# A change to a kernel

A Trainium2 kernel in raw Bass. Each change is traced through the code before it is run; then its result is given, and at the end why.

## The inputs

From the reference program:

~~~python
kernel_name = 'mk_sandwich_d1_jaxref_r8_333c8b'
~~~

The reference program's inputs, by name, type and shape:

~~~text
L0_attn_hidden_states: float32 [2, 1024, 512]
L0_attn_Wq: float32 [512, 4096]
L0_attn_Wk: float32 [512, 1024]
L0_attn_Wv: float32 [512, 1024]
L0_attn_Wo: float32 [4096, 512]
L0_ffn_w1: float32 [1376, 512]
L0_ffn_w2: float32 [1376, 512]
L0_ffn_w3: float32 [512, 1376]
~~~

## The kernel

This version passes the check below. Parts that the changes do not touch are left out, as marked.

~~~python
from contextlib import ExitStack
import numpy as np
import concourse.bass as bass
from concourse import mybir
F32 = mybir.dt.float32
F16 = mybir.dt.float16
BF16 = mybir.dt.bfloat16
ALU = mybir.AluOpType
ACT = mybir.ActivationFunctionType
AX = mybir.AxisListType
P = 128
HID = 512
NC = HID // P
HEADS, KVH = 32, 8
GRP = HEADS // KVH
BATCH, SEQ, WIN = 2, 1024, 64
TILES = BATCH * SEQ // P
TPB = SEQ // P
STEP = 4
TURNS = KVH * TILES
STEPS = TURNS // STEP
FFN = 1376
FC = (FFN + P - 1) // P
FLAST = FFN - (FC - 1) * P
QW = GRP * P
KVW = 2 * P
WW = QW + KVW + HID
WSCALE = 256.0
HSCALE = 16.0
ATT_SCALE = float(P) ** -0.5
EPS = 1e-5
MASKED = -1e30
ARENA_BASE = 16512
ARENA = 229368 - 16512 - 24
BLK = 64
# ... lines 36 to 38 left out
NF4_MAX = 576
assert NF4_COLS == STEPS * NF4_PIECE + len(NF4_WIDE) * (NF4_MAX - NF4_PIECE)
PEEL = 4
LATE = 28
NF4_STEPS = (range(0, 2), range(2, 5), range(5, 10), range(10, 15))
CODE = np.array([-1.0, -0.6961928009986877, -0.5250730514526367, -0.39491748809814453,
# ... lines 45 to 47 left out
BOUND = ((CODE[:-1] + CODE[1:]) * np.float32(0.5)).astype(np.float32)
DELTA = (CODE[1:] - CODE[:-1]).astype(np.float32)
class Tile:
    def __init__(self, i, p):
        self.i, self.p = i, p
    def real(self):
        return not isinstance(self.i, int) or 0 <= STEP * self.i + self.p < TURNS
    def back(self, lag):
        q = self.p - lag
        return Tile(self.i + q // STEP, q % STEP) if q // STEP else Tile(self.i, q)
    def count(self):
        return self.i * STEP + (self.p + 1)
def number(t):
    return t.i * STEP + t.p if isinstance(t.i, int) else None
def jobs_for(t):
    return min(t.i + NC, STEPS) if isinstance(t.i, int) else t.i + NC
def width_of(i):
    return NF4_MAX if isinstance(i, int) and i in NF4_WIDE else NF4_PIECE
def wait_tile(eng, sem, t, back=0):
    v = t.count() - back
    if isinstance(v, int) and v <= 0:
        return
    eng.wait_ge(sem, v)
def turns(eng, turn):
    for i in range(PEEL):
        for p in range(STEP):
            turn(Tile(i, p))
    with eng.Fori(PEEL, LATE) as i:
        for p in range(STEP):
            turn(Tile(i, p))
    for i in range(LATE, STEPS):
        for p in range(STEP):
            turn(Tile(i, p))
def layer(nc, x, wq, wk, wv, wo, wf, cosc, sinc, winmask, causal, cumsum, identc, keepc, dq, out):
# ... lines 82 to 88 left out
    def piece_of(flat, i):
        if not isinstance(i, int) or i <= LATE:
            return flat[0:narrow].rearrange("(i p n) -> p i n", p=P, n=NF4_PIECE)[:, i, :]
        lo = narrow + sum(P * width_of(j) for j in range(LATE + 1, i))
        return flat[lo:lo + P * width_of(i)].rearrange("(p n) -> p n", p=P)
    with ExitStack() as whole:
        def sem(name):
            return whole.enter_context(nc.semaphore(name))
        whole.enter_context(nc.sbuf_tensor("arena", [P, ARENA // 4], F32))
        sizes = {F32: 4, F16: 2, BF16: 2}
        top = 0
        def place(name, shape, dt, off):
            return nc.alloc_sbuf_tensor_at(name, shape, dt, offset=ARENA_BASE + off, align_bytes=32)
        def sb(name, shape, dt=F32):
            nonlocal top
            off = top
            top += (int(np.prod(shape[1:])) * sizes[dt] + 31) // 32 * 32
            assert top <= ARENA
            at[name] = off
            return place(name, shape, dt, off)
        at = {}
        bank = [whole.enter_context(nc.psum_tensor(f"bank{j}", [P, 512], F32)) for j in range(8)]
# ... lines 111 to 200 left out
        names = """q_done kv_done small_done qrT_done at_done sc_done pt_done u_done qsT_done ktT_done o_done
# ... lines 202 to 205 left out
            x_st x_mv x_var x_ln x_rs x_shift x_norm x_turned x_hi x_lo zeroed id_in
            f_in f_maxd f_safed f_recd f_nrmd f_sd f_ad f_dqd f_out""".split()
        s = {n: sem("s_" + n) for n in names}
        x_in = [sem(f"x_in{g}") for g in range(TILES // STEP)]
# ... lines 210 to 218 left out
        def part_of(job, part):
            lo, hi = part_columns[part]
            if part == 3:
                first = isinstance(job, int) and job < NC
                return (o_raw[job] if first else raw_o[:]), lo, hi, s["wo_sc"], s["wo_hi"], s["wo_lo"], job + 1
            return (raw_qkv[:, lo:hi], lo, hi, s["wqk_sc"], s["wqk_hi"], s["wqk_lo"], job * 3 + (part + 1))
# ... lines 225 to 229 left out
        def x_tile_at(n):
            return n + 2 if n is not None and 2 <= n < TILES - 2 else None
        G, U, turn_bank, Y = bank[0], bank[1], bank[2:4], bank[4:8]
        LAST = TURNS - TILES
# ... lines 234 to 236 left out
        TURN_FROM = STEP
        tiles_of = lambda c: range(STEP + 2 * (c - TURN_FROM), STEP + 2 * (c - TURN_FROM) + 2)
        early = [(k, c) for c in range(2) for k in "gu"] + [("x", t) for t in range(STEP)]
        EARLY_TURN = LAST + 5
# ... lines 241 to 253 left out
        def item_at(n):
            return early[n - EARLY_TURN] if n is not None and 0 <= n - EARLY_TURN < len(early) else None
        def shown(item):
            kind, j = item
# ... lines 258 to 270 left out
        def rows_of(g, q):
            return rows[:].rearrange("p (g q) n -> p g q n", q=STEP)[:, g, q, :]
        def after(eng, sm, per, g, n):
            v = g * per + n
            if isinstance(v, int) and v <= 0:
                return
            eng.wait_ge(sm, v)
        last_turn = Tile(STEPS - 1, STEP - 1)
        block = whole.enter_context(nc.Block())
        @block.sync
        def _(sp):
            def load_x(g):
                ts = slice(g * STEP, (g + 1) * STEP)
                sp.dma_start(rows[:, ts, :], x_rows[:, ts, :]).then_inc(x_in[g], 16)
            def load_first(job):
                sp.dma_start(w_raw[job][:, 0:QW], wq_v[job, 0]).then_inc(w_raw_in[job], 16)
                sp.dma_start(w_raw[job][:, QW:QW + P], wk_v[job, 0]).then_inc(w_raw_in[job], 16)
                sp.dma_start(w_raw[job][:, QW + P:], wv_v[job, 0]).then_inc(w_raw_in[job], 16)
            def load_weights(c, k, job):
                sp.wait_ge(s["wqk_lo"], job * 3)
                sp.dma_start(raw_qkv[:, 0:QW], wq_v[c, k]).then_inc(s["raw_a"], 16)
                sp.dma_start(raw_qkv[:, QW:QW + P], wk_v[c, k]).then_inc(s["raw_a"], 16)
                sp.dma_start(raw_qkv[:, QW + P:], wv_v[c, k]).then_inc(s["raw_a"], 16)
                sp.wait_ge(s["wo_lo"], job)
                sp.dma_start(raw_o[:], wo_v[c, k]).then_inc(s["raw_b"], 16)
            def load_piece(i):
                if not (isinstance(i, int) and i == 0):
                    sp.wait_ge(s["f_nrmd"], i)
                sp.dma_start(f_raw[:, 0:width_of(i)], piece_of(wf, i)).then_inc(s["f_in"], 16)
            def store_piece(i):
                sp.wait_ge(s["f_dqd"], i + 1)
                sp.dma_start(piece_of(dq, i), f_dq[:, 0:width_of(i)]).then_inc(s["f_out"], 16)
            def load_residual(t):
                if t >= 2 * STEP:
                    sp.wait_ge(r["x1"], t - 2 * STEP + 1)
                sp.dma_start(xr[t % (2 * STEP)][:], x_rows[:, t, :]).then_inc(xr_in[t % (2 * STEP)], 16)
            def load_ffn(n):
                kind, j = jobs[n]
                m = width(j)
                if n >= 4:
                    sp.wait_ge(r["turned"], where[jobs[n - 4]] + 1)
                if kind == "w3":
                    sp.dma_start(wt[:, n % 4, 0:m * HID // P].rearrange("p (j n) -> p j n", n=m),
                                 w3_v[:, :, j * P:j * P + m]).then_inc(w_in[n % 4], 16)
                else:
                    row = "gu".index(kind) * FFN + j * P
                    sp.dma_start(wt[0:m, n % 4, :], w12_v[row:row + m, :]).then_inc(w_in[n % 4], 16)
# ... lines 318 to 335 left out
            with sp.Fori(1, KVH - 1) as k:
                for c in range(NC):
                    load_weights(c, k + 1, k * NC + (NC + c))
                    load_piece(k * NC + (c + 1))
                    store_piece(k * NC + (c - 1))
            for i in range(LATE, STEPS):
                if i + 1 < STEPS:
                    load_piece(i + 1)
                store_piece(i - 1)
                if i == LATE:
# ... lines 346 to 349 left out
                    for n in range(4):
                        load_ffn(n)
            store_piece(STEPS - 1)
            wait_tile(sp, s["wo_done"], last_turn)
            for t in range(STEP, 2 * STEP):
                load_residual(t)
            sp.wait_ge(s["f_out"], 16 * STEPS)
            for n in range(4, len(jobs)):
                load_ffn(n)
# ... lines 359 to 361 left out
            def group(g):
                for q in range(STEP):
                    after(sp, f["oa"] if q % 2 else f["o"], STEP // 2, g, q // 2 + 1)
                    out4 = out_rows.rearrange("p (g q) n -> p g q n", q=STEP)
                    sp.dma_start(out4[:, g, q, :], yo[:, q, :]).then_inc(f_out[q], 16)
# ... lines 367 to 372 left out
        def _(pool):
            nc.gpsimd.memset(vm[:], 0.0).then_inc(s["z_id"], 1)
            def rotate_q(t):
                r = t.p % 2
                wait_tile(pool, s["qrope_d"], t)
                nc.gpsimd.tensor_tensor(qc[:, r, :], qc[:, r, :], qs[:, r, :], ALU.add).then_inc(s["qrope_p"], 1)
            def rotate_k(t):
                r = t.p % 2
                wait_tile(pool, s["krope_d"], t)
                nc.gpsimd.tensor_tensor(kc[:, r, :], kc[:, r, :], ks[:, r, :], ALU.add).then_inc(s["krope_p"], 1)
            def softmax_q(t):
                r = t.p % 2
                wait_tile(pool, s["rq_d"], t)
                v = qe[:, r, :].rearrange("p (h n) -> p h n", h=GRP)
                nc.gpsimd.tensor_tensor(v, v, rq[:, r, :].unsqueeze(2).to_broadcast([P, GRP, P]),
                                        ALU.mult).then_inc(s["qn_p"], 1)
            def softmax_p(t):
                r = t.p % 2
                wait_tile(pool, s["rp_d"], t)
                v = pr[:, r, :].rearrange("p (h n) -> p h n", h=GRP)
                nc.gpsimd.tensor_tensor(v, v, rp[:, r, :].unsqueeze(2).to_broadcast([P, GRP, P]),
                                        ALU.mult).then_inc(s["pn_p"], 1)
            def split_low(job, part):
                src, lo, hi, _, high, low, n = part_of(job, part)
                pool.wait_ge(high, n - split_before(part))
                nc.gpsimd.tensor_tensor(wl[:, job % 8, lo:hi], src, wh[:, job % 8, lo:hi], ALU.subtract).then_inc(low, 1)
            def nf4_add(t):
                w = width_of(t.i)
                for k in NF4_STEPS[t.p]:
                    pool.wait_ge(s["f_sd"], t.i * 15 + (k + 1))
                    if k == 1:
                        if not (isinstance(t.i, int) and t.i == 0):
                            pool.wait_ge(s["f_dqd"], t.i)
                        nc.gpsimd.tensor_tensor(f_acc[:, 0:w], f_s[:, 0, 0:w], f_s[:, 1, 0:w], ALU.add)\
                            .then_inc(s["f_ad"], 1)
                    elif k > 1:
                        pool.wait_ge(s["f_ad"], t.i * 14 + (k - 1))
                        nc.gpsimd.tensor_tensor(f_acc[:, 0:w], f_acc[:, 0:w], f_s[:, k % 8, 0:w], ALU.add)\
                            .then_inc(s["f_ad"], 1)
            def residual(t):
                pool.wait_ge(xr_in[t % (2 * STEP)], 16 * (t // (2 * STEP) + 1))
                pool.wait_ge(r["z"], t + 1)
                nc.gpsimd.tensor_tensor(rows[:, t, :], rows[:, t, :], xr[t % (2 * STEP)][:], ALU.add).then_inc(r["x1"], 1)
            def turn(t):
                l1, n = t.back(1), number(t)
                if l1.real():
                    rotate_q(l1)
                rotate_k(t)
                if n == 0:
                    for job in range(NC):
                        split_low(job, 3)
                if l1.real():
                    softmax_q(l1)
                    nf4_add(l1)
                    softmax_p(l1)
                if n is not None and 0 <= n - LAST - 5 < STEP:
                    residual(n - LAST - 5)
                if not (isinstance(t.i, int) and t.i >= LATE):
                    split_low(t.i + NC, t.p)
                if n == TILES - 1:
                    pool.wait_ge(s["x_norm"], TILES)
                    nc.gpsimd.memset(acc[:, TILES - 3:TILES, :], 0.0).then_inc(s["zeroed"], 1)
# ... lines 435 to 439 left out
            def low_hidden(g, c):
                n = width(c)
                after(pool, f["hh"], FC, g, c + 1)
                after(pool, f["y"], FC, g, c - 1)
                nc.gpsimd.tensor_tensor(hl[0:n, c % 2, :], hf[0:n, c % 2, :], hh[0:n, c % 2, :], ALU.subtract)\
                    .then_inc(f["hl"], 1)
            def group(g):
                for c in range(FC):
                    low_hidden(g, c)
                    if isinstance(g, int) and 1 <= c <= TILES // STEP - 1:
                        for t in range(c * STEP, (c + 1) * STEP):
                            residual(t)
                for n, q in enumerate(range(1, STEP, 2)):
                    after(pool, f["za"], STEP // 2, g, n + 1)
                    nc.gpsimd.tensor_tensor(yo[:, q, :], yo[:, q, :], rows_of(g, q), ALU.add).then_inc(f["oa"], 1)
# ... lines 455 to 458 left out
        def _(act):
# ... lines 460 to 478 left out
            def head_mask(t):
                if t.p == 0:
                    nc.scalar.activation(win0[:], win[:, t.i % 2, 0:P], ACT.Copy).then_inc(s["head_mask"], 1)
# ... lines 482 to 493 left out
            def decays(t):
# ... lines 495 to 501 left out
                nc.scalar.activation(edT[:, r, :], SM[:, P:P + 130], ACT.Exp)
                if t.p == 0 and not (isinstance(t.i, int) and t.i == 0):
                    nc.scalar.activation(em[:, 0, :], SM[:, 2 * P:2 * P + 1], ACT.Exp,
                                         bias=keep[:].unsqueeze(2)[:, t.i % 2, :])
                nc.scalar.activation(ked, ked, ACT.Exp, scale=-1.0).then_inc(s["dec_ev"], 1)
            def copy_qrT(t):
                wait_tile(act, s["qrT_done"], t)
                wait_tile(act, s["sc_done"], t, 2)
                nc.scalar.activation(qrT[:, t.p % 2].rearrange("p b h n -> p h b n"),
                                     X0[:].rearrange("p (h b n) -> p h b n", h=GRP, b=2), ACT.Copy)\
                    .then_inc(s["qrT_ev"], 1)
            def p_exps(t):
                r = t.p % 2
                wait_tile(act, s["pmx_d"], t)
                wait_tile(act, s["pt_done"], t, 2)
                for j in range(GRP):
                    last = nc.scalar.activation(pr[:, r, j * P:(j + 1) * P], SC[:, j * P:(j + 1) * P], ACT.Exp,
                                                bias=pmx[:, r, j:j + 1], scale=-1.0,
                                                accum_out=psm[:, r, j:j + 1])
                last.then_inc(s["p_exp"], 1)
            def copy_pa(t):
                wait_tile(act, s["pt_done"], t)
                wait_tile(act, s["o_done"], t, 2)
                if number(t) == 0:
                    act.wait_ge(s["wo_lo"], NC)
                nc.scalar.activation(pa[:, t.p % 2, :], X1[:], ACT.Copy).then_inc(s["pa_ev"], 1)
            def copy_ktT(t):
                wait_tile(act, s["ktT_done"], t)
                nc.scalar.activation(ktT[:, t.p % 2, :], SM[:, 0:P], ACT.Copy).then_inc(s["ktT_ev"], 1)
            def split_high(i, job, part):
                src, lo, hi, scaled, high, _, n = part_of(job, part)
                first = isinstance(job, int) and job < NC
                if part == 0:
                    act.wait_ge(s["raw_a"], (job - (NC - 1)) * 48)
# ... lines 536 to 540 left out
                nc.scalar.activation(src, src, ACT.Copy, scale=WSCALE).then_inc(scaled, 1)
                if not (isinstance(i, int) and i <= 0):
                    act.wait_ge(s["q_done"] if part < 3 else s["wo_done"], i * STEP)
                act.wait_ge(scaled, n - split_before(part))
                nc.scalar.activation(wh[:, job % 8, lo:hi], src, ACT.Copy).then_inc(high, 1)
            def copy_o(t):
                wait_tile(act, s["o_done"], t)
                wait_tile(act, s["wo_done"], t, 2)
                nc.scalar.activation(oT[:, t.p % 2].rearrange("p h b n -> p b h n"),
                                     PO[:].rearrange("p (b h n) -> p b h n", b=2, h=GRP), ACT.Copy)\
                    .then_inc(s["oT_ev"], 1)
            def normalise_x(t):
                if t >= STEP:
                    act.wait_ge(s["x_turned"], t - STEP + 1)
                act.wait_ge(s["x_shift"], t // STEP + 1)
                nc.scalar.activation(xn[:, t % STEP, :], rows[:, t, :], ACT.Identity, scale=stats["x"][3][:, t:t + 1],
                                     bias=stats["x"][4][:, t:t + 1]).then_inc(s["x_norm"], 1)
            def x_high(t, tb):
                act.wait_ge(s["x_turned"], t + 1)
                nc.scalar.activation(xh[:, :, t, :], tb[:].rearrange("p (c n) -> p c n", c=NC),
                                     ACT.Copy).then_inc(s["x_hi"], 1)
            def normalise(kind, t):
                act.wait_ge(r[kind + "_shift"], t + 1 if t < STEP else STEP + 1)
                if kind == "new":
                    if t < STEP:
                        act.wait_ge(s["x_turned"], TILES)
                    else:
                        act.wait_ge(r["turned"], where[("x", t - STEP)] + 1)
                nc.scalar.activation(xn[:, t % STEP, :] if kind == "new" else rows[:, t, :], rows[:, t, :],
                                     ACT.Identity, scale=stats[kind][3][:, t:t + 1],
                                     bias=stats[kind][4][:, t:t + 1]).then_inc(r["xn" if kind == "new" else "z"], 1)
            def inverse_deviation(kind, var, ln, rs, ts, n):
                act.wait_ge(var, n)
                nc.scalar.activation(stats[kind][2][:, ts], stats[kind][2][:, ts], ACT.Ln).then_inc(ln, 1)
                act.wait_ge(ln, n)
                nc.scalar.activation(stats[kind][3][:, ts], stats[kind][2][:, ts], ACT.Exp, scale=-0.5).then_inc(rs, 1)
            def x_deviation(g):
                inverse_deviation("x", s["x_var"], s["x_ln"], s["x_rs"], slice(g * STEP, (g + 1) * STEP), g + 1)
            def tile_deviation(kind, t):
                inverse_deviation(kind, r[kind + "_var"], r[kind + "_ln"], r[kind + "_rs"], slice(t, t + 1), t + 1)
            def later_deviation(kind):
                act.wait_ge(r[kind + "_var"], STEP + TILES // STEP - 1)
                nc.scalar.activation(stats[kind][2][:, STEP:], stats[kind][2][:, STEP:], ACT.Sqrt).then_inc(r[kind + "_sd"], 1)
            def high(item):
                act.wait_ge(r["turned"], where[item] + 1)
                _, src, hi, _ = shown(item)
                nc.scalar.activation(hi, src, ACT.Copy, scale=1.0 if item[0] == "x" else WSCALE)\
                    .then_inc(r["high"], 1)
            def turn(t):
                l1, l2, l3, n = t.back(1), t.back(2), t.back(3), number(t)
                if l3.real():
                    copy_o(l3)
                if l1.real():
                    q_exps(l1)
                    decays(l1)
                    copy_qrT(l1)
                if n in (0, 3, 7):
                    x_deviation({0: 1, 3: 2, 7: 3}[n])
                if n is not None and 0 <= n - LAST - 4 < STEP:
                    tile_deviation("att", n - LAST - 4)
                if n is not None and 0 <= n - LAST - 7 < STEP:
                    tile_deviation("new", n - LAST - 7)
                k_exps(t)
                head_mask(t)
                if n == 0:
                    for job in range(NC):
                        split_high(0, job, 3)
                if l2.real():
                    copy_pa(l2)
                if x_tile_at(n):
                    x_high(x_tile_at(n), PW)
                if item_at(n):
                    high(item_at(n))
                if l1.real():
                    p_exps(l1)
                if not (isinstance(t.i, int) and t.i >= LATE):
                    split_high(t.i, t.i + NC, t.p)
                if n is not None and STEP <= n + 3 < TILES:
                    normalise_x(n + 3)
                if n is not None and 0 <= n - LAST - 5 < STEP:
                    normalise("att", n - LAST - 5)
                if n is not None and 0 <= n - LAST - 8 < STEP:
                    normalise("new", n - LAST - 8)
                if l1.real():
                    copy_ktT(l1)
            def first_high(job):
                act.wait_ge(w_raw_in[job], 48)
                nc.scalar.activation(wh[:, job, 0:QW + KVW], w_raw[job], ACT.Copy, scale=WSCALE).then_inc(s["w0_hi"], 1)
# ... lines 629 to 639 left out
            def silu(g, c):
                n = width(c)
                after(act, f["gate"], FC, g, c + 1)
                after(act, f["hf"], FC, g, c - 1)
                nc.scalar.activation(sg[0:n, c % 2, :], G[0:n, :], ACT.Silu, scale=1.0 / WSCALE).then_inc(f["sg"], 1)
            def high_hidden(g, c):
                n = width(c)
                after(act, f["hf"], FC, g, c + 1)
                after(act, f["y"], FC, g, c - 1)
                nc.scalar.activation(hh[0:n, c % 2, :], hf[0:n, c % 2, :], ACT.Copy).then_inc(f["hh"], 1)
            def finish(g):
                after(act, f["var"], 1, g, 1)
                nc.scalar.activation(ysd[:, :], ysd[:, :], ACT.Sqrt).then_inc(f["sd"], 1)
                after(act, f["shift"], 1, g, 1)
                for q in range(1, STEP, 2):
                    after(act, f_out[q], 16, g, 0)
                    nc.scalar.activation(yo[:, q, :], Y[q][:], ACT.Identity, scale=yrs[:, q:q + 1],
                                         bias=ysh[:, q:q + 1]).then_inc(f["za"], 1)
            l1, l2, l3 = last_turn, last_turn.back(1), last_turn.back(2)
            copy_o(l3)
            q_exps(l1)
            decays(l1)
            copy_qrT(l1)
            copy_pa(l2)
            p_exps(l1)
            copy_ktT(l1)
            copy_o(l2)
            copy_pa(l1)
            silu(0, 0)
            high_hidden(0, 0)
            copy_o(l1)
            silu(0, 1)
            for item in alone:
                high(item)
            high_hidden(0, 1)
            later_deviation("att")
            for t in range(STEP, 2 * STEP):
                normalise("att", t)
            for c in range(2, FC):
                for item in within[c][0:3]:
                    high(item)
                silu(0, c)
                for item in within[c][3:]:
                    high(item)
                high_hidden(0, c)
                if c < TILES // STEP:
                    for t in range(c * STEP, (c + 1) * STEP):
                        normalise("att", t)
                if c >= TURN_FROM:
                    if c == TURN_FROM:
                        later_deviation("new")
                    for t in tiles_of(c):
                        if t < TILES:
                            normalise("new", t)
            finish(0)
            with act.Fori(1, TILES // STEP) as g:
                for c in range(FC):
                    silu(g, c)
                    high_hidden(g, c)
                finish(g)
        @block.vector
        def _(dve):
            nc.vector.memset(sr[:], 0.0).then_inc(s["sr_d"], 1)
            nc.vector.memset(krT[:], 0.0).then_inc(s["z_id"], 1)
            cos_b = lambda t, n: cos[:, t.i % 2, t.p, :].unsqueeze(1).to_broadcast([P, n, P // 2])
            sin_b = lambda t, half, n: sin[:, t.i % 2, t.p, half, :].unsqueeze(1).to_broadcast([P, n, P // 2])
            def rope(t, src, n, dc, ds, done):
                s4 = src.rearrange("p (h a n) -> p h a n", h=n, a=2)
                d4 = ds.rearrange("p (h a n) -> p h a n", h=n, a=2)
                nc.vector.tensor_tensor(dc.rearrange("p (h n) -> p h n", n=P // 2),
                                        src.rearrange("p (h n) -> p h n", n=P // 2), cos_b(t, 2 * n), ALU.mult)
                nc.vector.tensor_tensor(d4[:, :, 0, :], s4[:, :, 1, :], sin_b(t, 0, n), ALU.mult)
                nc.vector.tensor_tensor(d4[:, :, 1, :], s4[:, :, 0, :], sin_b(t, 1, n), ALU.mult).then_inc(done, 1)
            def use_k(t):
                r = t.p % 2
                wait_tile(dve, s["kv_done"], t)
                nc.vector.tensor_reduce(kmx[:, r, :], PKV[:, 0:P], AX.X, ALU.max, negate=True).then_inc(s["kmx_d"], 1)
                nc.vector.tensor_scalar(kneg, PKV[:, 0:P], 0.0, 1.0 / WSCALE, ALU.min, ALU.mult)\
                    .then_inc(s["kneg_d"], 1)
                wait_tile(dve, s["small_done"], t, 2)
                rope(t, PKV[:, 0:P], 1, kc[:, r, :], ks[:, r, :], s["krope_d"])
            def log_decay(t):
                r = t.p % 2
                wait_tile(dve, s["l1_ev"], t)
                wait_tile(dve, s["kneg_d"], t)
                wait_tile(dve, s["small_done"], t, 2)
                nc.vector.tensor_tensor(gh[:, r, :], kneg, kabs[:, r, :], ALU.subtract)
                nc.vector.tensor_tensor(kneg, kneg, kabs[:, r, :], ALU.subtract).then_inc(s["g_d"], 1)
            def low_decay(t):
                r = t.p % 2
                wait_tile(dve, s["g_d"], t)
                nc.vector.tensor_tensor(gl[:, r, :], kneg, gh[:, r, :], ALU.subtract).then_inc(s["gl_d"], 1)
            def use_q(t):
                r = t.p % 2
                wait_tile(dve, s["q_done"], t)
                nc.vector.tensor_reduce(qmx[:, r, :], PQ[:].rearrange("p (h n) -> p h n", h=GRP), AX.X, ALU.max,
                                        negate=True).then_inc(s["qmx_d"], 1)
                wait_tile(dve, s["qrT_done"], t, 2)
                rope(t, PQ[:], GRP, qc[:, r, :], qs[:, r, :], s["qrope_d"])
            def gla_k(t):
                r = t.p % 2
                wait_tile(dve, s["ke_ev"], t)
                nc.vector.reciprocal(rks[:, r, :], ksum[:, r, :]).then_inc(s["rks_d"], 1)
                wait_tile(dve, s["rks_d"], t)
                wait_tile(dve, s["dec_ev"], t)
                wait_tile(dve, s["u_done"], t, 2)
                nc.vector.scalar_tensor_tensor(out=kt[:, r, :], in0=ke[:, r, :], scalar=rks[:, r, :], in1=ked,
                                               op0=ALU.mult, op1=ALU.mult).then_inc(s["kt_d"], 1)
            def gla_q(t):
                r = t.p % 2
                wait_tile(dve, s["qsT_done"], t)
                wait_tile(dve, s["dec_ev"], t)
                wait_tile(dve, s["o_done"], t, 2)
                if number(t) == 0:
                    dve.wait_ge(s["wo_lo"], NC)
                nc.vector.tensor_tensor(qtT[:, r].rearrange("p b h n -> p h b n"),
                                        X0[:].rearrange("p (h b n) -> p h b n", h=GRP, b=2),
                                        edT[:, r, 0:P].rearrange("p (b n) -> p b n", b=2).unsqueeze(1)
                                        .to_broadcast([P, GRP, 2, WIN]), ALU.mult)\
                    .then_inc(s["qt_d"], 1)
            def q_sums(t):
                r = t.p % 2
                wait_tile(dve, s["q_exp"], t)
                wait_tile(dve, s["qn_p"], t, 2)
                nc.vector.reciprocal(rq[:, r, :], qsum[:, r, :]).then_inc(s["rq_d"], 1)
            def p_max(t):
                r = t.p % 2
                wait_tile(dve, s["sc_done"], t)
                nc.vector.memset(pause[:], 0.0)
                for j in range(GRP):
                    sl = slice(j * P, (j + 1) * P)
                    mask = win[:, 1, sl] if t.p or j >= 2 else win0[:]
                    last = nc.vector.tensor_tensor_reduce(SC[:, sl], SC[:, sl], mask, -1.0, -MASKED, ALU.add,
                                                          ALU.min, pmx[:, r, j:j + 1])
                last.then_inc(s["pmx_d"], 1)
            def p_sums(t):
                r = t.p % 2
                wait_tile(dve, s["p_exp"], t)
                wait_tile(dve, s["pn_p"], t, 2)
                nc.vector.reciprocal(rp[:, r, :], psm[:, r, :]).then_inc(s["rp_d"], 1)
            def merge(t):
                wait_tile(dve, s["at_done"], t)
                wait_tile(dve, s["pn_p"], t)
                v = pr[:, t.p % 2, :]
                half = lambda a: a.rearrange("p (h n) -> p h n", h=GRP)[:, 0:2, 0:WIN]
                nc.vector.scalar_tensor_tensor(out=half(v), in0=half(X1[:]), scalar=0.0, in1=half(v),
                                               op0=ALU.max, op1=ALU.add)
                nc.vector.scalar_tensor_tensor(out=v[:, 2 * P:], in0=X1[:, 2 * P:], scalar=0.0, in1=v[:, 2 * P:],
                                               op0=ALU.max, op1=ALU.add).then_inc(s["pm_d"], 1)
            def state(t):
                r, nxt = t.p % 2, t.back(-1)
                wait_tile(dve, s["u_done"], t)
                nc.vector.tensor_tensor(su, SM[:, 0:P], sr[:, r, :], ALU.add).then_inc(s["su_d"], 1)
                if not nxt.real():
                    return
                wait_tile(dve, s["dec_ev"], nxt)
                scale = edT[:, 1 - r, P:P + 1]
                if nxt.p == 0:
                    scale = em[:, 0, :]
                wait_tile(dve, s["su_d"], t)
                nc.vector.tensor_scalar(sr[:, 1 - r, :], su, edT[:, r, P - 1:P], scale, ALU.mult, ALU.mult)\
                    .then_inc(s["sr_d"], 1)
            def add_out(t):
                wait_tile(dve, s["wo_done"], t)
                a = acc[:].rearrange("p (g q) n -> p g q n", q=STEP)[:, t_index(t), t.p, :]
                n = number(t)
                if n is not None and n < TILES - 3:
                    dve.wait_ge(s["x_norm"], n + 1)
                    nc.vector.tensor_copy(a, PW[:]).then_inc(s["acc_d"], 1)
                else:
                    nc.vector.tensor_tensor(a, PW[:], a, ALU.add).then_inc(s["acc_d"], 1)
            def nf4_blocks(i):
                w = width_of(i)
                dve.wait_ge(s["f_in"], i * 16 + 16)
                fmax = f_max[:, i % 2, 0:w // BLK]
                nc.vector.tensor_reduce(fmax, blocks(f_raw, w), AX.X, ALU.max, apply_absolute_value=True)\
                    .then_inc(s["f_maxd"], 1)
                dve.wait_ge(s["f_maxd"], i + 1)
                nc.vector.scalar_tensor_tensor(out=f_safe[:, 0:w // BLK], in0=fmax, scalar=0.0, in1=fmax,
                                               op0=ALU.is_equal, op1=ALU.add).then_inc(s["f_safed"], 1)
                dve.wait_ge(s["f_safed"], i + 1)
                nc.vector.reciprocal(f_rec[:, 0:w // BLK], f_safe[:, 0:w // BLK]).then_inc(s["f_recd"], 1)
            def nf4(t):
                i, w = t.i, width_of(t.i)
                if t.p == 0:
                    dve.wait_ge(s["f_recd"], i + 1)
                    nc.vector.tensor_tensor(blocks(f_nrm, w), blocks(f_raw, w),
                                            f_rec[:, 0:w // BLK].unsqueeze(2).to_broadcast([P, w // BLK, BLK]), ALU.mult)\
                        .then_inc(s["f_nrmd"], 1)
                    dve.wait_ge(s["f_nrmd"], i + 1)
                for k in NF4_STEPS[t.p]:
                    if k >= 8:
                        dve.wait_ge(s["f_ad"], i * 14 + max(k - 8, 1))
                    elif not (isinstance(i, int) and i == 0):
                        dve.wait_ge(s["f_ad"], i * 14 - (6 - k if k < 7 else 0))
                    nc.vector.tensor_scalar(f_s[:, k % 8, 0:w], f_nrm[:, 0:w], float(BOUND[k]), float(DELTA[k]),
                                            ALU.is_gt, ALU.mult).then_inc(s["f_sd"], 1)
            def nf4_end(i):
                w = width_of(i)
                dve.wait_ge(s["f_ad"], i * 14 + 14)
                if not (isinstance(i, int) and i == 0):
                    dve.wait_ge(s["f_out"], i * 16)
                nc.vector.scalar_tensor_tensor(
                    out=blocks(f_dq, w), in0=blocks(f_acc, w), scalar=float(CODE[0]),
                    in1=f_max[:, i % 2, 0:w // BLK].unsqueeze(2).to_broadcast([P, w // BLK, BLK]),
                    op0=ALU.add, op1=ALU.mult).then_inc(s["f_dqd"], 1)
            def variance(kind, sst, smv, svar, tiles, eps):
                st, mv, sd = stats[kind][0:3]
                for t in tiles:
                    if kind == "new":
                        dve.wait_ge(r["x1"], t + 1)
                    nc.vector.bn_stats(st[:, t, :], rows[:, t, :]).then_inc(sst, 1)
                for t in tiles:
                    dve.wait_ge(sst, t + 1)
                    nc.vector.bn_aggr(mv[:, t, :], st[:, t, :]).then_inc(smv, 1)
                ts = slice(tiles[0], tiles[-1] + 1)
                dve.wait_ge(smv, tiles[-1] + 1)
                nc.vector.tensor_scalar(sd[:, ts], mv[:, ts, 1], eps, None, ALU.add).then_inc(svar, 1)
            def shift(kind, rs_ready, n, ts, done):
                mv, _, rs, sh = stats[kind][1:5]
                dve.wait_ge(rs_ready, n)
                nc.vector.scalar_tensor_tensor(out=sh[:, ts], in0=mv[:, ts, 0], scalar=-1.0, in1=rs[:, ts],
                                               op0=ALU.mult, op1=ALU.mult).then_inc(done, 1)
            def x_statistics(g):
                dve.wait_ge(x_in[g], 16)
                variance("x", s["x_st"], s["x_mv"], s["x_var"], range(g * STEP, (g + 1) * STEP), EPS)
            def x_shift(g):
                shift("x", s["x_rs"], g + 1, slice(g * STEP, (g + 1) * STEP), s["x_shift"])
            def statistics(kind, tiles):
                variance(kind, r[kind + "_st"], r[kind + "_mv"], r[kind + "_var"], tiles,
                         EPS * WSCALE * WSCALE if kind == "att" else EPS)
            def tile_shift(kind, t):
                shift(kind, r[kind + "_rs"], t + 1, slice(t, t + 1), r[kind + "_shift"])
            def later_shift(kind):
                _, _, sd, rs, _ = stats[kind]
                dve.wait_ge(r[kind + "_sd"], 1)
                nc.vector.reciprocal(rs[:, STEP:], sd[:, STEP:]).then_inc(r[kind + "_rs"], 1)
                shift(kind, r[kind + "_rs"], STEP + 1, slice(STEP, TILES), r[kind + "_shift"])
            def x_low(t, tb):
                dve.wait_ge(s["x_hi"], t + 1)
                nc.vector.tensor_tensor(xl[:, :, t, :], tb[:].rearrange("p (c n) -> p c n", c=NC),
                                        xh[:, :, t, :], ALU.subtract).then_inc(s["x_lo"], 1)
            def low(item):
                dve.wait_ge(r["high"], where[item] + 1)
                _, src, hi, lo = shown(item)
                if item[0] == "x":
                    nc.vector.tensor_tensor(lo, src, hi, ALU.subtract).then_inc(r["low"], 1)
                else:
                    nc.vector.scalar_tensor_tensor(out=lo, in0=src, scalar=WSCALE, in1=hi,
                                                   op0=ALU.mult, op1=ALU.subtract).then_inc(r["low"], 1)
            def turn(t):
                l1, l2, l3, n = t.back(1), t.back(2), t.back(3), number(t)
                use_k(t)
                if l1.real():
                    q_sums(l1)
                if t.p == 1 and not (isinstance(t.i, int) and t.i == 0):
                    nf4_end(t.i - 1)
                if l1.real():
                    gla_k(l1)
                if l2.real():
                    merge(l2)
                if l3.real():
                    add_out(l3)
                if l2.real():
                    state(l2)
                if l1.real():
                    p_max(l1)
                log_decay(t)
                low_decay(t)
                if t.p:
                    nf4(t)
                elif isinstance(t.i, int) and t.i == 0:
                    nf4_blocks(0)
                if t.p == 1 and not (isinstance(t.i, int) and t.i == STEPS - 1):
                    nf4_blocks(t.i + 1)
                if x_tile_at(n):
                    x_low(x_tile_at(n), PW)
                if item_at(n):
                    low(item_at(n))
                if n is not None and 0 <= n - LAST - 3 < STEP:
                    statistics("att", range(n - LAST - 3, n - LAST - 2))
                if n is not None and 0 <= n - LAST - 4 < STEP:
                    tile_shift("att", n - LAST - 4)
                if n is not None and 0 <= n - LAST - 6 < STEP:
                    statistics("new", range(n - LAST - 6, n - LAST - 5))
                if n is not None and 0 <= n - LAST - 7 < STEP:
                    tile_shift("new", n - LAST - 7)
                if l1.real():
                    p_sums(l1)
                use_q(t)
                if l1.real():
                    gla_q(l1)
                if t.p == 0:
                    nf4(t)
                if n in (2, 6):
                    x_statistics({2: 2, 6: 3}[n])
                if n in (0, 4, 8):
                    x_shift({0: 1, 4: 2, 8: 3}[n])
                if n == TILES - 1:
                    dve.wait_ge(s["zeroed"], 1)
            def first_low(job):
                dve.wait_ge(s["w0_hi"], job + 1)
                nc.vector.scalar_tensor_tensor(out=wl[:, job, 0:QW + KVW], in0=w_raw[job], scalar=WSCALE,
                                               in1=wh[:, job, 0:QW + KVW], op0=ALU.mult, op1=ALU.subtract)\
                    .then_inc(s["wqk_lo"], 3)
            x_statistics(0)
            first_low(0)
            x_shift(0)
            first_low(1)
            for t in range(STEP):
                x_low(t, x_bank[t])
            first_low(2)
            first_low(3)
            dve.wait_ge(s["id_in"], 16)
            nc.vector.tensor_copy(identb[:], ident[:]).then_inc(s["z_id"], 1)
            dve.wait_ge(s["consts"], 96)
            nc.vector.tensor_copy(win[:].rearrange("p a n -> p (a n)"), stage[:, 0:1024]).then_inc(s["z_id"], 1)
            nc.vector.tensor_copy(cau[:], stage[:, 1024:1536]).then_inc(s["z_id"], 1)
            nc.vector.tensor_copy(cumh[:], cum[:]).then_inc(s["z_id"], 1)
            dve.wait_ge(s["z_id"], 6)
            x_statistics(1)
            turns(dve, turn)
            def hidden(g, c):
                n = width(c)
                after(dve, f["sg"], FC, g, c + 1)
                after(dve, f["up"], FC, g, c + 1)
                after(dve, f["hl"], FC, g, c - 1)
                nc.vector.scalar_tensor_tensor(out=hf[0:n, c % 2, :], in0=U[0:n, :],
                                               scalar=HSCALE / WSCALE, in1=sg[0:n, c % 2, :],
                                               op0=ALU.mult, op1=ALU.mult).then_inc(f["hf"], 1)
            def finish(g):
                for q in range(STEP):
                    if q < STEP - 1:
                        after(dve, f["yq"], STEP - 1, g, q + 1)
                    else:
                        after(dve, f["y"], FC, g, FC)
                    nc.vector.bn_stats(yst[:, q, :], Y[q][:]).then_inc(f["st"], 1)
                after(dve, f["st"], STEP, g, STEP)
                nc.vector.memset(ysd[:, :], 0.0)
                for q in range(STEP):
                    nc.vector.bn_aggr(ymv[:, q, :], yst[:, q, :]).then_inc(f["mv"], 1)
                after(dve, f["mv"], STEP, g, STEP)
                nc.vector.tensor_scalar(ysd[:, :], ymv[:, :, 1], EPS * (WSCALE * HSCALE) ** 2, None, ALU.add)\
                    .then_inc(f["var"], 1)
                after(dve, f["sd"], 1, g, 1)
                after(dve, f["za"], STEP // 2, g, 0)
                nc.vector.reciprocal(yrs[:, :], ysd[:, :]).then_inc(f["rs"], 1)
                after(dve, f["rs"], 1, g, 1)
                nc.vector.scalar_tensor_tensor(out=ysh[:, :], in0=ymv[:, :, 0], scalar=-1.0, in1=yrs[:, :],
                                               op0=ALU.mult, op1=ALU.mult).then_inc(f["shift"], 1)
                for n, q in enumerate(range(0, STEP, 2)):
                    after(dve, f_out[q], 16, g, 0)
                    nc.vector.tensor_scalar(yo[:, q, :], Y[q][:], ymv[:, q, 0:1], yrs[:, q:q + 1],
                                            ALU.subtract, ALU.mult).then_inc(f["z"], 1)
                for n, q in enumerate(range(0, STEP, 2)):
                    after(dve, f["z"], STEP // 2, g, n + 1)
                    nc.vector.tensor_tensor(yo[:, q, :], yo[:, q, :], rows_of(g, q), ALU.add).then_inc(f["o"], 1)
            later = lambda g: range(g * STEP, (g + 1) * STEP)
            l1, l2, l3 = last_turn, last_turn.back(1), last_turn.back(2)
            q_sums(l1)
            gla_k(l1)
            merge(l2)
            add_out(l3)
            state(l2)
            p_max(l1)
            p_sums(l1)
            gla_q(l1)
            merge(l1)
            add_out(l2)
            nf4_end(STEPS - 1)
            hidden(0, 0)
            add_out(l1)
            statistics("att", later(1))
            for item in alone:
                low(item)
            hidden(0, 1)
            statistics("att", later(2))
            statistics("att", later(3))
            later_shift("att")
            for c in range(2, FC):
                for item in within[c]:
                    low(item)
                hidden(0, c)
                if c <= TILES // STEP:
                    statistics("new", later(c - 1))
                if c == TURN_FROM:
                    later_shift("new")
            finish(0)
            with dve.Fori(1, TILES // STEP) as g:
                for c in range(FC):
                    hidden(g, c)
                finish(g)
        @block.tensor
        def _(pe):
            slot = lambda t: (t.i // NC) % 2 * NC
            def turn_x(t, tb):
                pe.wait_ge(s["x_norm"], t + 1)
                for c in range(NC):
                    last = nc.tensor.transpose(tb[:, c * P:(c + 1) * P], xn[:, t % STEP, c * P:(c + 1) * P], ident[:])
                last.then_inc(s["x_turned"], 1)
            def decays_and_krT(t):
                r = t.p % 2
                wait_tile(pe, s["gl_d"], t)
                wait_tile(pe, s["krope_p"], t)
                wait_tile(pe, s["ktT_ev"], t, 1)
                for g, start in ((gh, True), (gl, False)):
                    nc.tensor.matmul(SM[:, 0:P], cumh[:, 0:P], g[:, r, :], start=start, stop=not start)
                for g, start in ((gh, True), (gl, False)):
                    nc.tensor.matmul(SM[:, P:P + 130], g[:, r, :], cumh[:], start=start, stop=not start)
                nc.tensor.transpose(SM[:, 260:260 + P], kc[:, r, :], ident[:]).then_inc(s["small_done"], 1)
            def turn_q(t):
                r = t.p % 2
                wait_tile(pe, s["qrope_p"], t)
                wait_tile(pe, s["qt_d"], t, 1)
                for h in range(GRP):
                    last = nc.tensor.transpose(X0[:, h * P:(h + 1) * P], qc[:, r, h * P:(h + 1) * P], ident[:])
                last.then_inc(s["qrT_done"], 1)
            def gla_scores(t):
                r = t.p % 2
                wait_tile(pe, s["qt_d"], t)
                wait_tile(pe, s["ktT_ev"], t)
                wait_tile(pe, s["pa_ev"], t, 1)
                half = lambda a: a.rearrange("p (h n) -> p h n", h=GRP)[:, 0:2, 0:WIN]
                nc.tensor.matmul(half(X1[:]), identb[:], half(cau[:]), start=True, stop=False)
                nc.tensor.matmul(X1[:, 2 * P:], identb[:], cau[:, 2 * P:], start=False, stop=False)
                for b in range(2):
                    keys = (b + 1) * WIN
                    for hp in range(2):
                        j = 2 * b + hp
                        last = nc.tensor.matmul(X1[:, j * P:j * P + keys],
                                                qtT[:, r, b, 2 * hp:2 * hp + 2, :].rearrange("p h n -> p (h n)"),
                                                ktT[:, r, 0:keys], start=False, stop=(j == 3))
                last.then_inc(s["at_done"], 1)
            def project_out(t):
                if t.p == 0:
                    pe.wait_ge(s["wo_lo"], jobs_for(t))
                wait_tile(pe, s["oT_ev"], t)
                wait_tile(pe, s["acc_d"], t, 1)
                n = number(t)
                if n is not None and x_tile_at(n + 2):
                    pe.wait_ge(s["x_lo"], x_tile_at(n + 2) + 1)
                if n is not None and item_at(n + 2):
                    pe.wait_ge(r["low"], where[item_at(n + 2)] + 1)
                sl = slot(t)
                for h in range(GRP):
                    for k, w in enumerate((wh, wl)):
                        last = nc.tensor.matmul(PW[:], oT[:, t.p % 2, h].rearrange("p b n -> p (b n)"),
                                                w[:, sl + h, QW + KVW:WW],
                                                start=(h == 0 and k == 0), stop=(h == GRP - 1 and k == 1))
                last.then_inc(s["wo_done"], 1)
            def project(t, dst, lo, hi, done):
                sl = slot(t)
                n = 0
                for c in range(NC):
                    for a, w in ((xh, wh), (xh, wl), (xl, wh)):
                        av = a[:].rearrange("p c (g q) n -> p c g q n", q=STEP)[:, c, t_index(t), t.p, :]
                        last = nc.tensor.matmul(dst, av, w[:, sl + c, lo:hi], start=(n == 0), stop=(n == 3 * NC - 1))
                        n += 1
                last.then_inc(done, 1)
            def project_q(t):
                wait_tile(pe, s["q_exp"], t, 1)
                project(t, PQ[:], 0, QW, s["q_done"])
            def project_kv(t):
                if t.p == 0:
                    pe.wait_ge(s["wqk_lo"], jobs_for(t) * 3)
                wait_tile(pe, s["kabs_ev"], t, 1)
                wait_tile(pe, s["gl_d"], t, 1)
                project(t, PKV[:, 0:KVW], QW, QW + KVW, s["kv_done"])
# ... lines 1108 to 1124 left out
            def probabilities(t):
                r = t.p % 2
                wait_tile(pe, s["pm_d"], t)
                for j in range(GRP):
                    last = nc.tensor.transpose(X1[:, j * P:(j + 1) * P], pr[:, r, j * P:(j + 1) * P], ident[:])
                last.then_inc(s["pt_done"], 1)
            def inter_and_update(t):
                r = t.p % 2
                wait_tile(pe, s["sr_d"], t)
                wait_tile(pe, s["oT_ev"], t, 1)
                nc.tensor.matmul(PO[:], sr[:, r, :], qtT[:, r].rearrange("p b h n -> p (b h n)"), start=True, stop=False)
                if t.back(-1).real():
                    wait_tile(pe, s["kt_d"], t.back(-1))
                    nc.tensor.matmul(SM[:, 0:P], kt[:, r, :], va[:, t.p, :], start=True, stop=True).then_inc(s["u_done"], 1)
            def qsT_and_ktT(t):
                r = t.p % 2
                wait_tile(pe, s["qn_p"], t)
                wait_tile(pe, s["qrT_ev"], t)
                for h in range(GRP):
                    last = nc.tensor.transpose(X0[:, h * P:(h + 1) * P], qe[:, r, h * P:(h + 1) * P], ident[:])
                last.then_inc(s["qsT_done"], 1)
                wait_tile(pe, s["kt_d"], t)
                wait_tile(pe, s["sr_d"], t)
                nc.tensor.transpose(SM[:, 0:P], kt[:, r, :], ident[:]).then_inc(s["ktT_done"], 1)
            def output(t):
                r = t.p % 2
                wait_tile(pe, s["pa_ev"], t)
                wait_tile(pe, s["v_ev"], t)
                for b, v in enumerate((vm, va)):
                    last = nc.tensor.matmul(PO[:, b * 256:(b + 1) * 256], v[:, t.p, :], pa[:, r, b * 256:(b + 1) * 256],
                                            start=False, stop=(b == 1))
                last.then_inc(s["o_done"], 1)
# ... lines 1157 to 1170 left out
            def turn(t):
                l1, l2, l3, n = t.back(1), t.back(2), t.back(3), number(t)
                project_kv(t)
                if l1.real():
                    decays_and_krT(l1)
                if l3.real():
                    project_out(l3)
                if l2.real():
                    gla_scores(l2)
                if l1.real():
                    turn_q(l1)
                if l2.real():
                    inter_and_update(l2)
                    probabilities(l2)
                if l1.real():
                    scores(l1)
                if x_tile_at(n):
                    if l3.real():
                        wait_tile(pe, s["acc_d"], l3)
                    turn_x(x_tile_at(n), PW)
                if item_at(n):
                    wait_tile(pe, s["acc_d"], l3)
                    turn_item(item_at(n))
                project_q(t)
                if l1.real():
                    qsT_and_ktT(l1)
                if l2.real():
                    output(l2)
            pe.wait_ge(s["id_in"], 16)
# ... lines 1200 to 1220 left out
            def down(g, c):
                n = width(c)
                after(pe, f["hl"], FC, g, c + 1)
                if isinstance(g, int):
                    pe.wait_ge(r["low"], where[("w3", c)] + 1)
                if c == 0:
# ... lines 1227 to 1314 left out
def kernel(L0_attn_hidden_states, L0_attn_Wq, L0_attn_Wk, L0_attn_Wv, L0_attn_Wo, L0_ffn_w1, L0_ffn_w2, L0_ffn_w3):
# ... lines 1316 to 1324 left out
    args = [nc.dram_tensor(k, v.shape, mybir.dt.from_np(v.dtype), kind="ExternalInput").ap() for k, v in arrays.items()]
    dq = nc.dram_tensor("dequantised", (3 * FFN * HID,), F32, kind="Internal").ap()
    out = nc.dram_tensor("out", (BATCH, SEQ, HID), F32, kind="ExternalOutput").ap()
# ... lines 1328 to 1330 left out
~~~

## The check

Each version is built for the chip and then run in the instruction-level simulator with its race detector on. The run must end, and the outputs must be finite and agree with the reference within bounds. A version can fail by a data race, a semaphore race, a deadlock, NaN or inf, wrong values, a read of memory that it has not written, or a refusal by the build. The simulator fills memory that was never written with NaN and refuses most reads of bytes that still belong to an earlier tile.

## Change 1, to the kernel above

~~~diff
--- before.py
+++ after.py
@@ -810,6 +810,8 @@
                     nc.vector.tensor_tensor(a, PW[:], a, ALU.add).then_inc(s["acc_d"], 1)
             def nf4_blocks(i):
                 w = width_of(i)
+                if not (isinstance(i, int) and i < 2):
+                    dve.wait_ge(s["f_dqd"], i - 1)
                 dve.wait_ge(s["f_in"], i * 16 + 16)
                 fmax = f_max[:, i % 2, 0:w // BLK]
                 nc.vector.tensor_reduce(fmax, blocks(f_raw, w), AX.X, ALU.max, apply_absolute_value=True)\
@@ -887,31 +889,31 @@
                 else:
                     nc.vector.scalar_tensor_tensor(out=lo, in0=src, scalar=WSCALE, in1=hi,
                                                    op0=ALU.mult, op1=ALU.subtract).then_inc(r["low"], 1)
+            def nf4_part(t):
+                if t.p == 1 and not (isinstance(t.i, int) and t.i == 0):
+                    nf4_end(t.i - 1)
+                if isinstance(t.i, int) and t.i == 0 and t.p == 0:
+                    nf4_blocks(0)
+                nf4(t)
+                if t.p == 1 and not (isinstance(t.i, int) and t.i == STEPS - 1):
+                    nf4_blocks(t.i + 1)
             def turn(t):
                 l1, l2, l3, n = t.back(1), t.back(2), t.back(3), number(t)
                 use_k(t)
                 if l1.real():
                     q_sums(l1)
-                if t.p == 1 and not (isinstance(t.i, int) and t.i == 0):
-                    nf4_end(t.i - 1)
-                if l1.real():
                     gla_k(l1)
                 if l2.real():
                     merge(l2)
                 if l3.real():
                     add_out(l3)
+                nf4_part(t)
                 if l2.real():
                     state(l2)
                 if l1.real():
                     p_max(l1)
                 log_decay(t)
                 low_decay(t)
-                if t.p:
-                    nf4(t)
-                elif isinstance(t.i, int) and t.i == 0:
-                    nf4_blocks(0)
-                if t.p == 1 and not (isinstance(t.i, int) and t.i == STEPS - 1):
-                    nf4_blocks(t.i + 1)
                 if x_tile_at(n):
                     x_low(x_tile_at(n), PW)
                 if item_at(n):
@@ -924,13 +926,10 @@
                     statistics("new", range(n - LAST - 6, n - LAST - 5))
                 if n is not None and 0 <= n - LAST - 7 < STEP:
                     tile_shift("new", n - LAST - 7)
+                use_q(t)
                 if l1.real():
                     p_sums(l1)
-                use_q(t)
-                if l1.real():
                     gla_q(l1)
-                if t.p == 0:
-                    nf4(t)
                 if n in (2, 6):
                     x_statistics({2: 2, 6: 3}[n])
                 if n in (0, 4, 8):
~~~

### Trace

1. The hunks, in order.
- Hunk 1: `nf4_blocks(i)` gains `dve.wait_ge(s["f_dqd"], i - 1)` for every i except the integers 0 and 1. It touches `f_dqd` and concerns `f_max[:, i % 2]`.
- Hunk 2: a new `nf4_part(t)` holds, in order, `nf4_end(t.i - 1)` at p=1, `nf4_blocks(0)` at turn 0, `nf4(t)`, and `nf4_blocks(t.i + 1)` at p=1. The vector `turn` calls it after `add_out(l3)` and before `state(l2)`. `nf4_end` moves from before `gla_k`, and the rest moves from after `low_decay` (p≠0) or the turn's end (p=0). Buffers: `f_raw`, `f_max`, `f_safe`, `f_rec`, `f_nrm`, `f_s`, `f_acc`, `f_dq`.
- Hunk 3: `use_q(t)` moves before `p_sums(l1)`, and the p=0 call of `nf4` at the end goes. No shape, operand or allocation changes.

2. The new wait: can it be met? The Vector engine increments `f_dqd` once per piece in `nf4_end`. In turn (1,1) `nf4_end(0)` makes it 1, then `nf4_blocks(2)` waits for 1. In turn (4,1), inside `Fori`, `nf4_end(3)` makes it 4 and `nf4_blocks(5)` waits for 4. In turn (30,1) `nf4_end(29)` makes it 30 and `nf4_blocks(31)` waits for 30. At (0,1) the call is `nf4_blocks(1)`, which is exempt, and i=31 issues no further blocks. The increment always stands earlier on the same queue. It is one engine's monotonic count, so no foreign increment can satisfy the wait.

3. Is `f_max` now overwritten too soon? `nf4_blocks(i+1)` writes slot (i+1)%2, which `nf4_end(i-1)` read shortly before. The Trainium skill's VectorE page warns that the drain between Vector operations is not a visibility fence. The added wait on `f_dqd` is a completion wait on exactly that reader, so the reuse is ordered.

4. `f_raw` and `f_rec`: `nf4(i,0)` reads both and increments `f_nrmd` to i+1. `load_piece(i+1)` waits for `f_nrmd` ≥ i+1, and `nf4_blocks(i+1)` waits for `f_in` ≥ (i+1)*16+16. So the new `f_rec` follows the completed read. Within blocks the chain `f_maxd`, `f_safed`, `f_recd` is intact, and `nf4` at p=0 still waits for `f_recd` ≥ i+1. At turn 0, `nf4_blocks(0)` precedes `nf4(0,0)`, so `f_rec` is written before its first read.

5. Does the ring `f_s[:, k % 8]` wait for something Pool can only do later? `NF4_STEPS` is 0-1, 2-4, 5-9, 10-14, and Pool runs `nf4_add(l1)` one turn behind.
- (i,0): k=0 and 1 wait for `f_ad` ≥ i*14-6 and -5, adds 8 and 9 of piece i-1, done in Pool turn (i-1,3).
- (i,1): adds 10 to 12 of i-1, from Pool turn (i,0).
- (i,2): k=5 and 6 need adds 13 and 14 of the previous piece; k=8 needs i*14+1, add 1, from Pool turn (i,1).
- (i,3): k=14 needs i*14+6, add 6, made by `nf4_add((i,2))` in Pool turn (i,3). This is the tightest case.

6. Following the tightest case: in Pool turn t=(i,3), before that add, stand `rotate_q(l1)` on `qrope_d` (vector turn t-1), `rotate_k(t)` on `krope_d` (from `use_k(t)`, first in vector turn t) and `softmax_q(l1)` on `rq_d` (from `q_sums(l1)`, also ahead of `nf4_part`). Its `f_sd` values come from vector turn t-1. Pool turn t-1 ended in `softmax_p(t-2)`, released by `p_sums` of vector turn t-1, and, while i < `LATE`, in `split_low`, fed by ScalarE turn t-1, whose `p_exps(t-2)` waits, of vector turn t-1, only for `p_max`. Nothing there needs `state(l2)`, `p_max(l1)` or `log_decay(t)` of turn t. No cycle closes.

7. `nf4_end` now stands behind `gla_k`, `merge` and `add_out`, while Pool's `nf4_add((i,0))` in turn (i,1) waits for `f_dqd` ≥ i at k=1. Does any of those three need Pool past that point?
- `merge(l2)` needs `pn_p(l2)`, from Pool turn (i,0).
- `gla_k(l1)` needs `ke_ev`, `dec_ev` and `u_done(t-3)`. PE reaches `small_done(l1)` on `gl_d(l1)` and `krope_p(l1)`, both from turn t-1.
- `add_out(l3)` needs `wo_done(l3)`, which needs `oT_ev(l3)` and earlier `acc_d`; at t.p=3 it also needs `wo_lo` ≥ i+4, complete after step i-1.
So Pool may sit at k=1 while the Vector engine reaches `nf4_end`. The interior of `q_exps` and `k_exps` is left out.

8. Does `nf4_blocks(i+1)` starve on its load? SP first runs `load_weights` for job i+4, waiting for `wqk_lo` ≥ 3(i+4) and `wo_lo` ≥ i+4. Step i-1 splits job i+3, finishing in Pool turn (i-1,3), before vector turn (i,1). Then `load_piece(i+1)` needs `f_nrmd` ≥ i+1, made in turn (i,0). `store_piece(i-1)` comes after the load. For `nf4_end(i-1)`, `f_out` ≥ 16(i-1) is the store of piece i-2, issued in the previous SP step. SP's first steps are left out; the vector prologue's four `first_low` calls give `wqk_lo` = 12, and Pool's four splits at n=0 give `wo_lo` = 4 without needing `log_decay(0)` on the printed lines.

9. `use_q(t)` before `p_sums(l1)`: can `q_done(t)` depend on `rp_d(l1)`? PE reaches `project_q(t)` after `probabilities(l2)` on `pm_d(l2)` from `merge`, `inter_and_update(l2)` on `sr_d(l2)` from turn t-1's state, `scores(l1)`, and the x or item transposes, on ScalarE normalisation of earlier turns or, for the weight items, on SP's `load_ffn`. It then waits for `q_exp(t-1)`. No printed wait leads to `softmax_p(l1)`. The body of `scores` is left out. `p_exps(l1)` needs `pmx_d(l1)`, still issued before `use_q`.

10. Was `p_sums`'s wait on `p_exp(l1)` guarding `use_q`? It writes `qmx`, `qc` and `qs`. `qc` and `qs` are freed by `qrT_done(t-2)`, which follows `qrope_p(t-2)`; `qmx` is freed through `q_done(t)`, since PE had waited for `q_exp(t-1)`. `p_sums` keeps its own waits and still precedes `gla_q`, whose waits are its own.

11. `state(l2)` comes later: may ScalarE overwrite `edT` or `em` first? The next `decays` depends on `small_done`, and PE waits there for `gl_d`, from `low_decay`, still after `state` in the turn. The order holds. The move adds no PSUM access and no operand form.

12. Weighing. The riskiest new access is `nf4_blocks(i+1)` overwriting the `f_max` half that `nf4_end(i-1)` has just read; `dve.wait_ge(s["f_dqd"], i - 1)` closes it. The most delicate progress point is k=14 at p=3, whose Pool chain needs only vector work ahead of `nf4_part`. No fault was found on the printed lines; residual doubt lies in the omitted SP opening, `scores` and possible arena aliasing. The forecast is a pass.

Verdict before the run: it passes the check (chance of passing: 87 in 100).

### Result

The version passed the check.

## Why change 1 passed

A near version failed with a data race:

~~~text
RaceCondition: Single-core race (core 0)
WRITE(f_max_126) without proper synchronization with prior op READ(f_max_126) which is DVE instruction #214, but this WRITE is only synchronized with DVE instructions through #209.
Prior Instruction I-4379 : DVE TensorScalarPtr wait:S[s_f_ad]>=14 out=[dt.float32@f_dq_99_set:[[576, 128], [1, 512]]] in=[dt.float32@f_acc_98_set:[[576, 128], [1, 512]], -1, dt.float32@f_max_126_set:[[18, 128], [1, 8], [0, 64]]] op0=AluOpType.add reverse0=False op1=AluOpType.mult reverse1=False apply_transpose=False is_tensor_scalar_addr=False is_scalar_tensor_tensor=True is_tensor_tensor_scan=False negate_second_output=False  update:S[s_f_dqd]++1
[cut]
~~~

From that version to this one:

~~~diff
--- before.py
+++ after.py
@@ -811,4 +811,6 @@
             def nf4_blocks(i):
                 w = width_of(i)
+                if not (isinstance(i, int) and i < 2):
+                    dve.wait_ge(s["f_dqd"], i - 1)
                 dve.wait_ge(s["f_in"], i * 16 + 16)
                 fmax = f_max[:, i % 2, 0:w // BLK]
~~~

The weakest place is the two-slot `f_max`. At turn (1,1) `nf4_end(0)` reads slot 0 through `f_max[:, i % 2, ...]`, and `nf4_blocks(2)` soon overwrites that slot with its `tensor_reduce`. Before the change, `gla_k` stood between them: its `reciprocal` increments `rks_d`, and `wait_tile(dve, s["rks_d"], t)` waits on an increment from an instruction queued behind `nf4_end`. The `su_d` wait in `state` and the `g_d` wait in `low_decay` stood between them too, each on an increment queued behind `nf4_end`. The change puts `gla_k` ahead of `nf4_end`, and leaves `state` and `low_decay` behind `nf4_blocks`. What remains between them is `nf4(t)`, whose waits at (1,1) are `f_ad` ≥ 10, 11 and 12, and then `f_in` ≥ 48. None of these follows from the read.

The near version's message shows that gap. The prior READ waits `S[s_f_ad]>=14`, which is i=0 in `i * 14 + 14`, so it is `nf4_end(0)`. The WRITE is likely `nf4_blocks(2)`; its instruction line is cut. Its synchronisation reaches only #209, short of #214. The added `dve.wait_ge(s["f_dqd"], i - 1)` waits for 1, the increment carried by that reader.

The rule, from the message: a Vector write over bytes that an earlier Vector instruction read, and that the writing instruction does not itself read, needs a wait or an explicit drain covering that read. The skill's VectorE page measures only stale read-after-write, so what the near version's overlap would do on a chip is not run.

The trace in hindsight. The forecast was right. Step 3 decided it: the reused `f_max` half is closed by a wait on its reader's own completion; step 2 shows that wait can always be met. Step 1 misplaces one call, since `nf4_blocks(0)` at p=0 stood after `low_decay`, not at the turn's end, and nothing rests on that. Step 3 did not name what had ordered the pair earlier: the self-waits on `rks_d` in `gla_k`, `su_d` in `state` and `g_d` in `low_decay`. Steps 7, 8 and 9 leaned partly on left-out bodies (`q_exps`, `k_exps`, SP's opening, `scores`), as they said. The pass settles for the checker the doubts about progress and about arena aliasing; it settles nothing about a chip.

To carry over. When a block moves within one engine's queue, list the self-waits it used to pass between a buffer's last read and its next overwrite, and check that a wait covering that read still stands in the new order.
